# A change to a kernel

A Trainium2 kernel in Tile. Each change is traced through the code before it is run; then its result is given, and at the end why.

## The inputs

From the reference program:

~~~python
kernel_name = 'mk_macaron_d1_jaxref_r4_2dcbd9'
~~~

The reference program's inputs, by name, type and shape:

~~~text
L0_attn_x: float32 [8, 512, 512]
L0_attn_Wq: float32 [512, 1024]
L0_attn_Wk: float32 [512, 256]
L0_attn_Wv: float32 [512, 128]
L0_attn_Wo: float32 [512, 512]
L0_attn_lq1: float32 [16, 32]
L0_attn_lq2: float32 [16, 32]
L0_attn_lk1: float32 [16, 32]
L0_attn_lk2: float32 [16, 32]
L0_attn_rms_w: float32 [32]
L0_ffn_router_w: float32 [512, 16]
L0_ffn_router_b: float32 [16]
L0_ffn_expert_w: float32 [512, 512]
L0_ffn_expert_b: float32 [512]
~~~

## The kernel

This version passes the check below. Parts that the changes do not touch are left out, as marked.

~~~python
from contextlib import ExitStack
import concourse.bass as bass
import concourse.tile as tile
from concourse import mybir
from concourse._compat import with_exitstack
from concourse.masks import make_identity
F32 = mybir.dt.float32
I32 = mybir.dt.int32
AF = mybir.ActivationFunctionType
ALU = mybir.AluOpType
AX = mybir.AxisListType
PSUM = bass.MemoryType.PSUM
P = 128
B, S, E = 8, 512, 512
NT = B * S // P
TPB = S // P
EC = E // P
H, KVH, D = 16, 4, 32
R = H // KVH
NEXP = 16
TOPK = B * S // NEXP
LAM_INIT = 0.8 - 0.6 * 1.0
LN_EPS = 1e-5
RMS_EPS = 1e-8
BIG = 1e30
C_COSQ, C_SINQ, C_COSK, C_SINK = 0, S, 2 * S, 3 * S
C_SWAP = 4 * S
C_BLK = C_SWAP + P
C_LOW = C_BLK + P
C_SEG = C_LOW + P
C_ALL = C_SEG + B
@with_exitstack
def macaron_kernel(
    ctx: ExitStack,
    tc: tile.TileContext,
    x: bass.AP,
    wq: bass.AP,
    wk: bass.AP,
    wv: bass.AP,
    wo: bass.AP,
    lq1: bass.AP,
    lq2: bass.AP,
    lk1: bass.AP,
    lk2: bass.AP,
    rms_w: bass.AP,
    router_w: bass.AP,
    router_b: bass.AP,
    expert_w: bass.AP,
    expert_b: bass.AP,
    consts: bass.AP,
    out: bass.AP,
):
    nc = tc.nc
    xt = x.rearrange("b (i p) e -> b p i e", p=P)
    outt = out.rearrange("b (i p) e -> b p i e", p=P)
    keep = ctx.enter_context(tc.tile_pool(name="keep", bufs=1))
# ... lines 57 to 105 stand in the diff
    neglam = keep.tile([P, H], F32, name="neglam")
    with tc.tile_pool(name="prep", bufs=1) as prep:
        sums = []
        for n, (a, c) in enumerate(((lq1, lk1), (lq2, lk2))):
            ta = prep.tile([P, H, D], F32, name=f"lqt{n}", tag=f"lqt{n}")
            tb = prep.tile([P, H, D], F32, name=f"lkt{n}", tag=f"lkt{n}")
            nc.gpsimd.dma_start(ta, a.partition_broadcast(P))
            nc.gpsimd.dma_start(tb, c.partition_broadcast(P))
            nc.vector.tensor_mul(ta, ta, tb)
            s = prep.tile([P, H], F32, name=f"lsum{n}", tag=f"lsum{n}")
            nc.vector.tensor_reduce(s, ta, AX.X, ALU.add)
            nc.scalar.activation(s, s, AF.Exp)
            sums.append(s)
# ... lines 119 to 125 stand in the diff
            st = pool.tile([P, 6], F32, name=f"st_{tag}_{i}", tag="st")
            nc.vector.bn_stats(st, x_sb[b][:, i, :])
            nc.vector.bn_aggr(mv[:, i, :], st)
        rstd = pool.tile([P, TPB], F32, name=f"rstd_{tag}", tag="rstd")
        nc.scalar.activation(rstd, mv[:, :, 1], AF.Sqrt, bias=ln_eps)
        nc.vector.reciprocal(rstd, rstd)
        return mv, rstd
    def ffn(f: int, last: bool):
        with tc.tile_pool(name=f"ffn_y{f}", bufs=1) as yp, tc.tile_pool(
            name=f"ffn_w{f}", bufs=2
# ... lines 136 to 141 stand in the diff
                mv, rstd = layernorm_stats(wp, b, f"f{f}_{b}")
                for i in range(TPB):
                    n = b * TPB + i
                    xn = wp.tile([P, E], F32, name=f"xn{f}_{n}", tag="xn")
                    nc.vector.tensor_scalar(
                        xn, x_sb[b][:, i, :], mv[:, i, 0:1], rstd[:, i : i + 1],
                        ALU.subtract, ALU.mult,
                    )
                    tp = pt.tile([P, EC, P], F32, name=f"tp{f}_{n}", tag="tp")
                    for c in range(EC):
                        nc.tensor.transpose(tp[:, c, :], xn[:, c * P : (c + 1) * P], ident)
                    xnT = wp.tile([P, EC, P], F32, name=f"xnT{f}_{n}", tag="xnT")
                    nc.scalar.copy(xnT, tp)
                    yps = py.tile([P, E], F32, name=f"yps{f}_{n}", tag="yps")
                    for c in range(EC):
                        nc.tensor.matmul(
                            lg[:, n, :], xnT[:, c, :], rw_sb[:, c, :],
                            start=(c == 0), stop=(c == EC - 1),
                        )
                    for c in range(EC):
                        nc.tensor.matmul(
                            yps, xnT[:, c, :], we_sb[:, c, :],
                            start=(c == 0), stop=(c == EC - 1),
                        )
                    nc.vector.tensor_add(y_sb[b][:, i, :], yps, eb_sb)
            l_sb = yp.tile([P, NT, NEXP], F32, name=f"l{f}", tag="l")
            nc.vector.tensor_tensor(
                l_sb, lg, rb_sb.unsqueeze(1).to_broadcast([P, NT, NEXP]), ALU.add
            )
            mx = yp.tile([P, NT], F32, name=f"mx{f}", tag="mx")
            nc.vector.tensor_reduce(mx, l_sb, AX.X, ALU.max)
            nc.vector.tensor_tensor(
                l_sb, l_sb, mx.unsqueeze(2).to_broadcast([P, NT, NEXP]), ALU.subtract
            )
            nc.scalar.activation(l_sb, l_sb, AF.Exp)
            sm = yp.tile([P, NT], F32, name=f"sm{f}", tag="sm")
            nc.vector.tensor_reduce(sm, l_sb, AX.X, ALU.add)
            nc.vector.reciprocal(sm, sm)
            pr = yp.tile([P, TPB, B, NEXP], F32, name=f"pr{f}", tag="pr")
            nc.vector.tensor_tensor(
                pr.rearrange("p i b n -> p b i n"),
                l_sb.rearrange("p (b i) n -> p b i n", i=TPB),
                sm.rearrange("p (b i) -> p b i", i=TPB).unsqueeze(3).to_broadcast(
                    [P, B, TPB, NEXP]
                ),
                ALU.mult,
            )
            tp = pt.tile([P, TPB, P], F32, name=f"tps{f}", tag="tp")
            for i in range(TPB):
                nc.tensor.transpose(
                    tp[:, i, :], pr[:, i].rearrange("p b n -> p (b n)"), ident
                )
            st = yp.tile([P, S], F32, name=f"sT{f}", tag="sT")
            nc.vector.tensor_copy(st, tp.rearrange("p i t -> p (i t)"))
            thr = yp.tile([P, 1], I32, name=f"thr{f}", tag="thr")
            nc.vector.memset(thr, 0)
            gt = yp.tile([P, S], F32, name=f"gt{f}", tag="gt")
            for bit in range(29, -1, -1):
                cand = wp.tile([P, 1], I32, name=f"cand{f}_{bit}", tag="cand")
                nc.vector.tensor_scalar(cand, thr, 1 << bit, None, ALU.bitwise_or)
                cnt = wp.tile([P, 1], F32, name=f"cnt{f}_{bit}", tag="cnt")
                nc.vector.tensor_scalar(
                    gt, st, cand.bitcast(F32), None, ALU.is_ge, ALU.add, accum_out=cnt
                )
                tot = p1.tile([P, 1], F32, name=f"tot{f}_{bit}", tag="tot")
                nc.tensor.matmul(tot, blk, cnt, start=True, stop=True)
                ge = wp.tile([P, 1], I32, name=f"ge{f}_{bit}", tag="ge")
                nc.vector.tensor_scalar(ge, tot, TOPK - 0.5, None, ALU.is_ge)
                nc.vector.scalar_tensor_tensor(
                    thr, ge, bit, thr, ALU.logical_shift_left, ALU.bitwise_or
                )
            tf = thr.bitcast(F32)
            cg = yp.tile([P, 1], F32, name=f"cg{f}", tag="cg")
            ce = yp.tile([P, 1], F32, name=f"ce{f}", tag="ce")
            eq = yp.tile([P, S], F32, name=f"eq{f}", tag="eq")
            nc.vector.tensor_scalar(gt, st, tf, None, ALU.is_gt, ALU.add, accum_out=cg)
            nc.vector.tensor_scalar(eq, st, tf, None, ALU.is_equal, ALU.add, accum_out=ce)
            tot = p1.tile([P, 1], F32, name=f"tote{f}", tag="tot")
            nc.tensor.matmul(tot, blk, cg, start=True, stop=False)
            nc.tensor.matmul(tot, low, ce, start=False, stop=True)
            need = yp.tile([P, 1], F32, name=f"need{f}", tag="need")
            nc.vector.tensor_scalar(need, tot, -1.0, float(TOPK), ALU.mult, ALU.add)
            rank = yp.tile([P, S], F32, name=f"rank{f}", tag="rank")
            nc.vector.tensor_tensor_scan(rank, eq, eq, 0.0, ALU.add, ALU.max)
            nc.vector.scalar_tensor_tensor(eq, rank, need, eq, ALU.is_le, ALU.mult)
            nc.vector.tensor_add(gt, gt, eq)
            nc.vector.tensor_mul(gt, gt, st)
            cps = p1.tile([P, TPB, B], F32, name=f"cps{f}", tag="tot")
            for i in range(TPB):
                nc.tensor.matmul(
                    cps[:, i, :], gt[:, i * P : (i + 1) * P], seg, start=True, stop=True
                )
            wt = yp.tile([P, TPB, B], F32, name=f"wt{f}", tag="wt")
            nc.vector.tensor_scalar(wt, cps, 0.5, None, ALU.mult)
            for b in range(B):
                for i in range(TPB):
                    nc.vector.scalar_tensor_tensor(
                        x_sb[b][:, i, :], y_sb[b][:, i, :], wt[:, i, b : b + 1],
                        x_sb[b][:, i, :], ALU.mult, ALU.add,
                    )
                if last:
# ... lines 243 to 453 stand in the diff
_OUT = ((B, S, E), "float32")
def _constants():
    import numpy as np
    c = np.zeros((P, C_ALL), np.float32)
    p = np.arange(P)
    theta = (1.0 / np.float32(10000.0) ** (np.arange(0, 2 * D, 2, dtype=np.float32) / np.float32(2 * D))).astype(np.float32)
    ang = np.arange(S, dtype=np.float32)[None, :] * theta[(p % (2 * D)) // 2][:, None]
    cos, sin = np.cos(ang), np.sin(ang)
    sin = np.where(p % 2 == 0, -1.0, 1.0)[:, None].astype(np.float32) * sin
    neg = np.float32(-1.0 / np.sqrt(D))
    c[:, C_COSQ : C_COSQ + S], c[:, C_SINQ : C_SINQ + S] = neg * cos, neg * sin
    c[:, C_COSK : C_COSK + S], c[:, C_SINK : C_SINK + S] = cos, sin
    c[p, C_SWAP + (p ^ 1)] = 1.0
    same = p[:, None] % NEXP == p[None, :] % NEXP
    c[:, C_BLK : C_BLK + P] = same
    c[:, C_LOW : C_LOW + P] = same & (p[:, None] // NEXP < p[None, :] // NEXP)
    c[p, C_SEG + p // NEXP] = 1.0
    return c
def kernel(**inputs):
    import numpy as np
    import concourse.bacc as bacc
    from concourse.bass_utils import run_bass_kernel_spmd
    a = {n: np.asarray(v) for n, v in inputs.items()}
    wq = a["L0_attn_Wq"].reshape(E, 2, 2, R, 2 * D).transpose(0, 1, 3, 2, 4).reshape(E, 2 * H * D)
    wo = a["L0_attn_Wo"].reshape(KVH, R, D, E).transpose(1, 0, 2, 3).reshape(E, E)
    arrays = {
        "x": a["L0_attn_x"],
        "wq": wq,
        "wk": a["L0_attn_Wk"],
        "wv": a["L0_attn_Wv"],
        "wo": wo,
        "lq1": a["L0_attn_lq1"],
        "lq2": a["L0_attn_lq2"],
        "lk1": a["L0_attn_lk1"],
        "lk2": a["L0_attn_lk2"],
        "rms_w": a["L0_attn_rms_w"],
        "router_w": a["L0_ffn_router_w"],
        "router_b": a["L0_ffn_router_b"],
        "expert_w": a["L0_ffn_expert_w"],
        "expert_b": a["L0_ffn_expert_b"],
        "consts": _constants(),
    }
    arrays = {f"in_{n}_dram": np.ascontiguousarray(v) for n, v in arrays.items()}
    nc = bacc.Bacc("TRN2", target_bir_lowering=False, num_devices=1)
    args = [
        nc.dram_tensor(n, v.shape, mybir.dt.from_np(v.dtype), kind="ExternalInput").ap()
        for n, v in arrays.items()
    ]
    args.append(
# ... lines 503 to 508 left out
~~~

## The check

Each version is built for the chip and then run in the instruction-level simulator with its race detector on. The run must end, and the outputs must be finite and agree with the reference within bounds. A version can fail by a data race, a semaphore race, a deadlock, NaN or inf, wrong values, a read of memory that it has not written, or a refusal by the build. The simulator fills memory that was never written with NaN and refuses most reads of bytes that still belong to an earlier tile. Tile gives a tile its slot at its first write; tiles of one tag take their slots in the order in which the code first writes them, while other ready work may be reordered; a deadlock over slots is found when the kernel is built.

## Change 1, to the kernel above

~~~diff
--- before.py
+++ after.py
@@ -57,49 +57,46 @@
     x_sb = [keep.tile([P, TPB, E], F32, name=f"x{b}", tag=f"x{b}") for b in range(B)]
     for b in range(B):
         (nc.sync if b % 2 == 0 else nc.scalar).dma_start(x_sb[b], xt[b])
-    we_sb = keep.tile([P, EC, E], F32, name="we_sb")
     rw_sb = keep.tile([P, EC, NEXP], F32, name="rw_sb")
-    eb_sb = keep.tile([P, E], F32, name="eb_sb")
     rb_sb = keep.tile([P, NEXP], F32, name="rb_sb")
     nc.gpsimd.dma_start(rw_sb, router_w.rearrange("(c p) n -> p c n", p=P))
-    nc.gpsimd.dma_start(we_sb, expert_w.rearrange("(c p) n -> p c n", p=P))
-    nc.gpsimd.dma_start(eb_sb, expert_b.partition_broadcast(P))
     nc.gpsimd.dma_start(rb_sb, router_b.partition_broadcast(P))
-    cst = keep.tile([P, C_ALL], F32, name="cst")
-    nc.gpsimd.dma_start(cst, consts)
-    cosq, sinq = cst[:, C_COSQ : C_COSQ + S], cst[:, C_SINQ : C_SINQ + S]
-    cosk, sink = cst[:, C_COSK : C_COSK + S], cst[:, C_SINK : C_SINK + S]
-    swap = cst[:, C_SWAP : C_SWAP + P]
-    blk = cst[:, C_BLK : C_BLK + P]
-    low = cst[:, C_LOW : C_LOW + P]
-    seg = cst[:, C_SEG : C_SEG + B]
+    cst = keep.tile([P, C_BLK - C_COSK], F32, name="cst")
+    nc.gpsimd.dma_start(cst, consts[:, C_COSK:C_BLK])
+    cosk, sink = cst[:, :S], cst[:, S : 2 * S]
+    swap = cst[:, C_SWAP - C_COSK : C_SWAP - C_COSK + P]
     ident = keep.tile([P, P], F32, name="ident")
     make_identity(nc, ident)
     mpos = keep.tile([P, S], F32, name="mpos")
-    mneg = keep.tile([P, S], F32, name="mneg")
-    for m, fill in ((mpos, BIG), (mneg, -BIG)):
-        nc.gpsimd.memset(m, 0.0)
+    nc.gpsimd.memset(mpos, 0.0)
+    nc.gpsimd.affine_select(
+        out=mpos, in_=mpos, compare_op=ALU.is_ge, fill=BIG, base=S - P, pattern=[[-1, S]],
+        channel_multiplier=1,
+    )
+    hsum = keep.tile([P, 4], F32, name="hsum")
+    nc.gpsimd.memset(hsum, 1.0 / D)
+    for base, mult in ((0, 1), (D - 1, -1)):
         nc.gpsimd.affine_select(
-            out=m,
-            in_=m,
-            compare_op=ALU.is_ge,
-            fill=fill,
-            base=S - P,
-            pattern=[[-1, S]],
-            channel_multiplier=1,
+            out=hsum, in_=hsum, compare_op=ALU.is_ge, fill=0.0, base=base,
+            pattern=[[-D * mult, 4]], channel_multiplier=mult,
         )
+    mhalf = keep.tile([P, 2 * H], F32, name="mhalf")
+    nc.gpsimd.memset(mhalf, -0.5)
     ln_eps = keep.tile([P, 1], F32, name="ln_eps")
     nc.gpsimd.memset(ln_eps, LN_EPS)
-    rms_eps = keep.tile([P, 1], F32, name="rms_eps")
-    nc.gpsimd.memset(rms_eps, RMS_EPS)
     wq_sb = keep.tile([P, EC, 2 * H * D], F32, name="wq_sb")
     wk_sb = keep.tile([P, EC, 2 * KVH * D], F32, name="wk_sb")
     wv_sb = keep.tile([P, EC, KVH * D], F32, name="wv_sb")
-    wo_sb = keep.tile([P, R, E], F32, name="wo_sb")
+    wo_sb = keep.tile([P, 2, 2, E], F32, name="wo_sb")
     nc.gpsimd.dma_start(wk_sb, wk.rearrange("(c p) n -> p c n", p=P))
     nc.gpsimd.dma_start(wv_sb, wv.rearrange("(c p) n -> p c n", p=P))
     nc.gpsimd.dma_start(wq_sb, wq.rearrange("(c p) n -> p c n", p=P))
-    nc.gpsimd.dma_start(wo_sb, wo.rearrange("(r p) n -> p r n", p=P))
+    wo_v = wo.rearrange("(rh rl gp par d) n -> par rh d gp rl n", rh=2, rl=2, gp=2, par=2)
+    for par in range(2):
+        for rh in range(2):
+            p0 = (2 * par + rh) * D
+            for gp in range(2):
+                nc.sync.dma_start(wo_sb[p0 : p0 + D, gp], wo_v[par, rh, :, gp])
     rms_sb = keep.tile([P, 1], F32, name="rms_sb")
     for g in range(KVH):
         nc.gpsimd.dma_start(rms_sb[g * D : (g + 1) * D, :], rms_w.rearrange("(d o) -> d o", o=1))
@@ -119,7 +116,8 @@
         nc.vector.tensor_sub(neglam, sums[1], sums[0])
         nc.vector.tensor_scalar_add(neglam, neglam, -LAM_INIT)
         nc.vector.tensor_scalar(rms_sb, rms_sb, 1.0 - LAM_INIT, None, ALU.mult)
-        nc.vector.tensor_scalar(wo_sb, wo_sb, rms_sb, None, ALU.mult)
+        wo_f = wo_sb.rearrange("p a b n -> p (a b n)")
+        nc.vector.tensor_scalar(wo_f, wo_f, rms_sb, None, ALU.mult)
     def layernorm_stats(pool, b, tag):
         mv = pool.tile([P, TPB, 2], F32, name=f"mv_{tag}", tag="mv")
         for i in range(TPB):
@@ -136,6 +134,14 @@
         ) as wp, tc.tile_pool(name=f"ffn_t{f}", bufs=2, space=PSUM) as pt, tc.tile_pool(
             name=f"ffn_p{f}", bufs=3, space=PSUM
         ) as py, tc.tile_pool(name=f"ffn_1{f}", bufs=1, space=PSUM) as p1:
+            we_sb = yp.tile([P, EC, E], F32, name=f"we{f}", tag="we")
+            eb_sb = yp.tile([P, E], F32, name=f"eb{f}", tag="eb")
+            nc.sync.dma_start(we_sb, expert_w.rearrange("(c p) n -> p c n", p=P))
+            nc.sync.dma_start(eb_sb, expert_b.partition_broadcast(P))
+            sel = yp.tile([P, C_ALL - C_BLK], F32, name=f"sel{f}", tag="sel")
+            nc.sync.dma_start(sel, consts[:, C_BLK:])
+            blk, low = sel[:, :P], sel[:, P : 2 * P]
+            seg = sel[:, C_SEG - C_BLK : C_SEG - C_BLK + B]
             y_sb = [yp.tile([P, TPB, E], F32, name=f"y{f}_{b}", tag=f"y{b}") for b in range(B)]
             lg = p1.tile([P, NT, NEXP], F32, name=f"lg{f}", tag="lg")
             for b in range(B):
@@ -243,211 +249,458 @@
                     (nc.sync if b % 2 == 0 else nc.scalar).dma_start(outt[b], x_sb[b])
     def attention():
         with tc.tile_pool(name="at", bufs=2) as ap, tc.tile_pool(
-            name="at_sc", bufs=2, space=PSUM
-        ) as psc, tc.tile_pool(name="at_t", bufs=3, space=PSUM) as pt, tc.tile_pool(
-            name="at_av", bufs=1, space=PSUM
-        ) as pav:
-            def bank(name):
-                return pt.tile([P, 4, P], F32, name=name, tag="t")
-            def load_tokens(b):
-                mv, rstd = layernorm_stats(ap, b, f"a{b}")
-                hT = ap.tile([P, EC, S], F32, name=f"hT{b}", tag="hT", bufs=1)
+            name="at_sc", bufs=1, space=PSUM
+        ) as psc, tc.tile_pool(name="at_t", bufs=1, space=PSUM) as pt, tc.tile_pool(
+            name="at_m", bufs=2, space=PSUM
+        ) as pm, tc.manual_schedule():
+            QSCALE = -1.0 / float(D) ** 0.5
+            def misc(name):
+                return pm.tile([P, S], F32, name=name, tag="m")
+            def norm_chain(b, st):
+                st["mv"] = ap.tile([P, TPB, 2], F32, name=f"mv{b}", tag="mv")
+                rstd = ap.tile([P, TPB], F32, name=f"rstd{b}", tag="rstd")
+                nmr = ap.tile([P, TPB], F32, name=f"nmr{b}", tag="nmr")
+                st["hT"] = ap.tile([P, EC, S], F32, name=f"hT{b}", tag="hT", bufs=1)
+                mv = st["mv"]
+                def stats(i):
+                    s6 = ap.tile([P, 6], F32, name=f"s6_{b}_{i}", tag="s6")
+                    nc.vector.bn_stats(s6, x_sb[b][:, i, :])
+                    nc.vector.bn_aggr(mv[:, i, :], s6)
+                def scale():
+                    nc.gpsimd.tensor_scalar(rstd, mv[:, :, 1], LN_EPS, None, ALU.add)
+                    nc.gpsimd.tensor_tensor(rstd, rstd, mhalf[:, :TPB], ALU.pow)
+                    nc.gpsimd.tensor_tensor(nmr, mv[:, :, 0], rstd, ALU.mult)
+                    nc.gpsimd.tensor_scalar(nmr, nmr, -1.0, None, ALU.mult)
+                hs = {}
+                def apply(i):
+                    hs[i] = ap.tile([P, E], F32, name=f"h{b}_{i}", tag="h", bufs=1)
+                    nc.gpsimd.tensor_scalar(
+                        hs[i], x_sb[b][:, i, :], rstd[:, i : i + 1], nmr[:, i : i + 1],
+                        ALU.mult, ALU.add,
+                    )
+                ps = {}
+                def turn_pe(i):
+                    ps[i] = misc(f"htp{b}_{i}")
+                    for c in range(EC):
+                        nc.tensor.transpose(
+                            ps[i][:, c * P : (c + 1) * P], hs[i][:, c * P : (c + 1) * P], ident
+                        )
+                def turn_act(i):
+                    nc.scalar.copy(
+                        st["hT"][:, :, i * P : (i + 1) * P],
+                        ps[i].rearrange("p (c t) -> p c t", c=EC),
+                    )
                 for i in range(TPB):
-                    h = ap.tile([P, E], F32, name=f"h{b}_{i}", tag="h")
-                    nc.vector.tensor_scalar(
-                        h, x_sb[b][:, i, :], mv[:, i, 0:1], rstd[:, i : i + 1],
-                        ALU.subtract, ALU.mult,
-                    )
-                    tp = bank(f"htp{b}_{i}")
-                    for c in range(EC):
-                        nc.tensor.transpose(tp[:, c, :], h[:, c * P : (c + 1) * P], ident)
-                    nc.scalar.copy(hT[:, :, i * P : (i + 1) * P], tp)
-                vps = bank(f"vps{b}")
+                    yield dict(DVE=lambda i=i: stats(i), cost=0.8)
+                yield dict(POOL=lambda: (scale(), apply(0)), cost=1.0)
                 for i in range(TPB):
+                    yield dict(
+                        PE=lambda i=i: turn_pe(i), ACT=lambda i=i: turn_act(i),
+                        POOL=(lambda i=i: apply(i + 1)) if i + 1 < TPB else None, cost=1.0,
+                    )
+            def value_chain(b, st):
+                v = ap.tile([P, TPB, KVH * D], F32, name=f"v{b}", tag="v")
+                st["v"] = v
+                ps = {}
+                def pe(h):
+                    ps[h] = misc(f"vps{b}_{h}")
+                    for ii in range(2):
+                        i = 2 * h + ii
+                        for c in range(EC):
+                            nc.tensor.matmul(
+                                ps[h][:, ii * P : (ii + 1) * P],
+                                st["hT"][:, c, i * P : (i + 1) * P], wv_sb[:, c, :],
+                                start=(c == 0), stop=(c == EC - 1),
+                            )
+                def act(h):
+                    nc.scalar.copy(
+                        v[:, 2 * h : 2 * h + 2, :].rearrange("p i d -> p (i d)"),
+                        ps[h][:, : 2 * P],
+                    )
+                for h in range(2):
+                    yield dict(PE=lambda h=h: pe(h), ACT=lambda h=h: act(h), cost=2.0)
+            def rope_chain(b, gp, n, st):
+                name = f"r{b}_{gp}_{n}"
+                c0 = gp * P if n == 0 else (gp * R + n - 1) * P
+                w = wk_sb if n == 0 else wq_sb
+                t = {}
+                def a_pe():
+                    t["ps"] = misc(f"{name}_ps")
                     for c in range(EC):
                         nc.tensor.matmul(
-                            vps[:, i, :], hT[:, c, i * P : (i + 1) * P], wv_sb[:, c, :],
+                            t["ps"], w[:, c, c0 : c0 + P], st["hT"][:, c, :],
                             start=(c == 0), stop=(c == EC - 1),
                         )
-                v = ap.tile([P, TPB, KVH * D], F32, name=f"v{b}", tag="v")
-                nc.scalar.copy(v, vps)
-                return hT, v
-            def rope(hT, w, cos, sin, name, tag, bufs):
-                ps = bank(f"{name}_ps").rearrange("p a t -> p (a t)")
-                for c in range(EC):
-                    nc.tensor.matmul(
-                        ps, w[:, c, :], hT[:, c, :], start=(c == 0), stop=(c == EC - 1)
-                    )
-                raw = ap.tile([P, S], F32, name=f"{name}_raw", tag="raw")
-                nc.scalar.copy(raw, ps)
-                sw = bank(f"{name}_sw").rearrange("p a t -> p (a t)")
-                nc.tensor.matmul(sw, swap, raw, start=True, stop=True)
-                o = ap.tile([P, S], F32, name=name, tag=tag, bufs=bufs)
-                nc.vector.tensor_mul(o, sw, sin)
-                nc.gpsimd.tensor_mul(raw, raw, cos)
-                nc.vector.tensor_add(o, o, raw)
-                return o
-            def project(b, gp, hT):
-                k = rope(hT, wk_sb[:, :, gp * P : (gp + 1) * P], cosk, sink, f"k{b}_{gp}", "k", 3)
-                q = []
-                for r in range(R):
-                    n = gp * R + r
-                    q.append(
-                        rope(hT, wq_sb[:, :, n * P : (n + 1) * P], cosq, sinq,
-                             f"q{b}_{gp}_{r}", "q", 9)
-                    )
-                return k, q
+                def a_act():
+                    t["raw"] = ap.tile([P, S], F32, name=f"{name}_raw", tag="raw")
+                    nc.scalar.activation(
+                        t["raw"], t["ps"], AF.Copy, scale=1.0 if n == 0 else QSCALE
+                    )
+                def b_pe():
+                    t["sw"] = misc(f"{name}_sw")
+                    nc.tensor.matmul(t["sw"], swap, t["raw"], start=True, stop=True)
+                def b_pool():
+                    t["rc"] = ap.tile([P, S], F32, name=f"{name}_rc", tag="rc")
+                    nc.gpsimd.tensor_mul(t["rc"], t["raw"], cosk)
+                def b_dve():
+                    o = ap.tile([P, S], F32, name=name, tag=f"kq{n}")
+                    st["kq"][gp][n] = o
+                    nc.vector.tensor_mul(o, t["sw"], sink)
+                def c_dve():
+                    o = st["kq"][gp][n]
+                    nc.vector.tensor_add(o, o, t["rc"])
+                yield dict(PE=a_pe, ACT=a_act, cost=3.5)
+                yield dict(PE=b_pe, POOL=b_pool, DVE=b_dve, cost=1.2)
+                yield dict(DVE=c_dve, cost=0.6)
+            def finish_chain(b, i, st):
+                name = f"f{b}_{i}"
+                t = {}
+                def a_pool():
+                    aT = st["aT"][i]
+                    t["sq"] = ap.tile([P, 4, P], F32, name=f"{name}_sq", tag="sq", bufs=1)
+                    nc.gpsimd.tensor_mul(t["sq"], aT, aT)
+                    t["u"] = ap.tile([P, H], F32, name=f"{name}_u", tag="u")
+                    z2 = st["z2"][:, i * H : (i + 1) * H]
+                    nc.gpsimd.tensor_tensor(t["u"], z2, z2, ALU.mult)
+                def b_pe():
+                    t["ss"] = misc(f"{name}_ss")
+                    for c in range(4):
+                        nc.tensor.matmul(
+                            t["ss"][:, c * 4 : (c + 1) * 4], t["sq"][:, c, :], hsum,
+                            start=True, stop=True,
+                        )
+                def b_dve():
+                    nc.vector.scalar_tensor_tensor(
+                        t["u"], t["u"], RMS_EPS, t["ss"][:, :H], ALU.mult, ALU.add
+                    )
+                def b_pool():
+                    nc.gpsimd.tensor_tensor(t["u"], t["u"], mhalf[:, :H], ALU.pow)
+                    t["ux"] = ap.tile([P, 4, P], F32, name=f"{name}_ux", tag="sq", bufs=1)
+                    nc.gpsimd.tensor_copy(
+                        t["ux"].rearrange("p c (h d) -> p (c h) d", d=D),
+                        t["u"].unsqueeze(2).to_broadcast([P, H, D]),
+                    )
+                def c_pe():
+                    t["f"] = misc(f"{name}_f")
+                    for c in range(4):
+                        nc.tensor.transpose(
+                            t["f"][:, c * P : (c + 1) * P],
+                            t["ux"][:, c, :], ident,
+                        )
+                def c_dve():
+                    t["an"] = ap.tile([P, 4, P], F32, name=f"{name}_an", tag="sq", bufs=1)
+                    nc.vector.tensor_tensor(
+                        t["an"], st["aT"][i], t["f"].rearrange("p (c q) -> p c q", c=4), ALU.mult
+                    )
+                def d_pe():
+                    t["o"] = misc(f"{name}_o")
+                    for c in range(4):
+                        nc.tensor.matmul(
+                            t["o"], t["an"][:, c, :], wo_sb[:, c // 2, c % 2, :],
+                            start=(c == 0), stop=(c == 3),
+                        )
+                def d_dve():
+                    nc.vector.tensor_add(x_sb[b][:, i, :], x_sb[b][:, i, :], t["o"])
+                yield dict(POOL=a_pool, cost=0.5)
+                yield dict(PE=b_pe, DVE=b_dve, POOL=b_pool, cost=1.0)
+                yield dict(PE=c_pe, DVE=c_dve, cost=1.0)
+                yield dict(PE=d_pe, DVE=d_dve, cost=3.5)
             def scores(u):
-                b, gp, i, par, r, k, q = (u[x] for x in ("b", "gp", "i", "par", "r", "k", "q"))
-                name = f"{b}_{gp}_{i}_{par}_{r}"
-                n = (i + 1) * P
-                sc = psc.tile([P, 2, S], F32, name=f"sc{name}", tag="sc")
-                e = ap.tile([P, 2, S], F32, name=f"e{name}", tag="e", bufs=3)
-                nb = ap.tile([P, 2], F32, name=f"nb{name}", tag="nb", bufs=4)
-                z = ap.tile([P, 2], F32, name=f"z{name}", tag="z", bufs=4)
-                for a in range(2):
-                    d0 = (2 * par + a) * D
-                    nc.tensor.matmul(
-                        sc[:, a, :n], q[r][d0 : d0 + D, i * P : (i + 1) * P],
-                        k[d0 : d0 + D, :n], start=True, stop=True,
-                    )
-                for a in range(2):
-                    nc.vector.tensor_tensor_reduce(
-                        out=e[:, a, :n], in0=sc[:, a, :n], in1=mpos[:, S - n :],
-                        scale=1.0, scalar=3e38, op0=ALU.add, op1=ALU.min,
-                        accum_out=nb[:, a : a + 1],
-                    )
-                    nc.scalar.activation(
-                        e[:, a, :n], e[:, a, :n], AF.Exp, bias=nb[:, a : a + 1], scale=-1.0,
-                        accum_out=z[:, a : a + 1],
-                    )
-                u.update(name=name, n=n, e=e, z=z)
+                i, n, nr, r0 = u["i"], u["n"], u["nr"], u["r0"]
+                kq = u["st"]["kq"][u["gp"]]
+                u["sc"] = [
+                    psc.tile([P, S], F32, name=f"sc{u['id']}_{j}", tag=f"sc{j}")
+                    for j in range(4)
+                ]
+                for r in range(nr):
+                    for j in range(4):
+                        nc.tensor.matmul(
+                            u["sc"][j][:, r * n : (r + 1) * n],
+                            kq[1 + r0 + r][j * D : (j + 1) * D, i * P : (i + 1) * P],
+                            kq[0][j * D : (j + 1) * D, :n], start=True, stop=True,
+                        )
+            def energies(u, js):
+                n, nr = u["n"], u["nr"]
+                if js[0] == 0:
+                    u["e"] = ap.tile([P, 4, S], F32, name=f"e{u['id']}", tag="e")
+                    u["nb"] = ap.tile([P, 4 * R], F32, name=f"nb{u['id']}", tag="nb")
+                    u["z"] = ap.tile([P, 4 * R], F32, name=f"z{u['id']}", tag="z")
+                for j in js:
+                    for r in range(nr):
+                        c = j * nr + r
+                        nc.vector.tensor_tensor_reduce(
+                            out=u["e"][:, j, r * n : (r + 1) * n],
+                            in0=u["sc"][j][:, r * n : (r + 1) * n], in1=mpos[:, S - n :],
+                            scale=1.0, scalar=3e38, op0=ALU.add, op1=ALU.min,
+                            accum_out=u["nb"][:, c : c + 1],
+                        )
+            def exps(u):
+                n, nr = u["n"], u["nr"]
+                for j in range(4):
+                    for r in range(nr):
+                        c = j * nr + r
+                        e = u["e"][:, j, r * n : (r + 1) * n]
+                        nc.scalar.activation(
+                            e, e, AF.Exp, bias=u["nb"][:, c : c + 1], scale=-1.0,
+                            accum_out=u["z"][:, c : c + 1],
+                        )
+            def factors(u):
+                nr = u["nr"]
+                u["rz"] = ap.tile([P, 4 * R], F32, name=f"rz{u['id']}", tag="rz")
+                nc.vector.reciprocal(u["rz"][:, : 4 * nr], u["z"][:, : 4 * nr])
+                u["nrz"] = ap.tile([P, 2, R], F32, name=f"nrz{u['id']}", tag="nrz")
+                rz0 = u["rz"][:, : 4 * nr].rearrange("p (q a r) -> p q a r", q=2, a=2)[:, :, 0, :]
+                nc.vector.tensor_scalar(u["nrz"][:, :, :nr], rz0, -1.0, None, ALU.mult)
+            def weigh(u):
+                n, nr, r0, gp = u["n"], u["nr"], u["r0"], u["gp"]
+                zl = ap.tile([P, 2, R], F32, name=f"zl{u['id']}", tag="zl")
+                z0 = u["z"][:, : 4 * nr].rearrange("p (q a r) -> p q a r", q=2, a=2)[:, :, 0, :]
+                nl = neglam.rearrange("p (g q r) -> p g q r", g=2, q=2)[:, gp, :, r0 : r0 + nr]
+                nc.gpsimd.tensor_tensor(zl[:, :, :nr], z0, nl, ALU.mult)
+                for par in range(2):
+                    j = 2 * par + 1
+                    for r in range(nr):
+                        c = j * nr + r
+                        e = u["e"][:, j, r * n : (r + 1) * n]
+                        nc.gpsimd.tensor_scalar(
+                            e, e, u["rz"][:, c : c + 1], zl[:, par, r : r + 1], ALU.mult, ALU.mult
+                        )
+                    ed = u["e"][:, j, : nr * n].rearrange("p (r n) -> p r n", r=nr)[:, :, n - P :]
+                    nc.gpsimd.affine_select(
+                        out=ed, in_=ed, compare_op=ALU.is_ge, fill=-BIG, base=0,
+                        pattern=[[0, nr], [-1, P]], channel_multiplier=1,
+                    )
             def difference(u):
-                name, n, e, z = (u[x] for x in ("name", "n", "e", "z"))
-                g = 2 * u["gp"] + u["par"]
-                h = g * R + u["r"]
-                rz = ap.tile([P, 2], F32, name=f"rz{name}", tag="rz", bufs=4)
-                nc.vector.reciprocal(rz, z)
-                cf = ap.tile([P, 1], F32, name=f"cf{name}", tag="cf", bufs=4)
-                nc.vector.scalar_tensor_tensor(
-                    cf, z[:, 0:1], neglam[:, h : h + 1], rz[:, 1:2], ALU.mult, ALU.mult
+                n, nr = u["n"], u["nr"]
+                u["t"] = ap.tile([P, 2, S], F32, name=f"t{u['id']}", tag="t")
+                u["nm"] = ap.tile([P, 2, R], F32, name=f"nm{u['id']}", tag="nm")
+                for par in range(2):
+                    for r in range(nr):
+                        s = slice(r * n, (r + 1) * n)
+                        nc.vector.tensor_tensor_reduce(
+                            out=u["t"][:, par, s], in0=u["e"][:, 2 * par, s],
+                            in1=u["e"][:, 2 * par + 1, s],
+                            scale=u["nrz"][:, par, r : r + 1], scalar=3e38,
+                            op0=ALU.add, op1=ALU.min, accum_out=u["nm"][:, par, r : r + 1],
+                        )
+            def exps2(u):
+                n, nr, gp, i = u["n"], u["nr"], u["gp"], u["i"]
+                z2 = u["st"]["z2"]
+                for par in range(2):
+                    for r in range(nr):
+                        rr = u["r0"] + r
+                        col = i * H + (gp * 2 + rr % 2) * 4 + par * 2 + rr // 2
+                        t = u["t"][:, par, r * n : (r + 1) * n]
+                        nc.scalar.activation(
+                            t, t, AF.Exp, bias=u["nm"][:, par, r : r + 1], scale=-1.0,
+                            accum_out=z2[:, col : col + 1],
+                        )
+            def turn_pe(u):
+                n, nr, i = u["n"], u["nr"], u["i"]
+                if u["r0"] == 0:
+                    u["grp"]["eT"] = ap.tile(
+                        [P, 2, i + 1, R, P], F32, name=f"eT{u['id']}", tag=f"eT{i % 2}", bufs=1
+                    )
+                u["tp"] = [
+                    pt.tile([P, S], F32, name=f"tp{u['id']}_{par}", tag=f"tp{par}")
+                    for par in range(2)
+                ]
+                for par in range(2):
+                    for c in range(i + 1):
+                        for r in range(nr):
+                            o = (c * nr + r) * P
+                            nc.tensor.transpose(
+                                u["tp"][par][:, o : o + P],
+                                u["t"][:, par, r * n + c * P : r * n + (c + 1) * P], ident,
+                            )
+            def turn_copy(u, par):
+                nr, r0, i = u["nr"], u["r0"], u["i"]
+                o = u["grp"]["eT"][:, par, :, r0 : r0 + nr, :]
+                s = u["tp"][par][:, : (i + 1) * nr * P].rearrange(
+                    "p (c r t) -> p c r t", c=i + 1, r=nr
                 )
-                t = ap.tile([P, S], F32, name=f"t{name}", tag="t", bufs=3)
-                nc.vector.scalar_tensor_tensor(
-                    t[:, :n], e[:, 1, :n], cf, e[:, 0, :n], ALU.mult, ALU.add
+                if par == 0:
+                    nc.vector.tensor_copy(o, s)
+                else:
+                    nc.scalar.copy(o, s)
+            def values_pe(u):
+                i, gp = u["i"], u["gp"]
+                eT, v = u["grp"]["eT"], u["st"]["v"]
+                av = misc(f"av{u['id']}")
+                u["av"] = av
+                for c in range(i + 1):
+                    for par in range(2):
+                        g = 2 * gp + par
+                        for rh in range(2):
+                            p0 = (2 * par + rh) * D
+                            nc.tensor.matmul(
+                                av[p0 : p0 + D, : 2 * P], v[:, c, g * D : (g + 1) * D],
+                                eT[:, par, c, 2 * rh : 2 * rh + 2, :].rearrange(
+                                    "p r t -> p (r t)"
+                                ),
+                                start=(c == 0), stop=(c == i), tile_position=(0, p0),
+                            )
+            def values_out(u):
+                gp, i = u["gp"], u["i"]
+                if gp == 0:
+                    u["st"]["aT"][i] = ap.tile([P, 4, P], F32, name=f"aT{u['id']}",
+                                               tag=f"aT{i}", bufs=1)
+                nc.vector.tensor_copy(
+                    u["st"]["aT"][i][:, 2 * gp : 2 * gp + 2, :].rearrange("p r t -> p (r t)"),
+                    u["av"][:, : 2 * P],
                 )
-                m = ap.tile([P, 1], F32, name=f"m{name}", tag="m", bufs=4)
-                nc.vector.tensor_tensor_reduce(
-                    out=t[:, :n], in0=t[:, :n], in1=mneg[:, S - n :], scale=1.0, scalar=-3e38,
-                    op0=ALU.add, op1=ALU.max, accum_out=m,
-                )
-                nm = ap.tile([P, 1], F32, name=f"nm{name}", tag="nm", bufs=4)
-                nc.vector.scalar_tensor_tensor(nm, m, -1.0, rz[:, 0:1], ALU.mult, ALU.mult)
-                col = u["i"] * H + u["r"] * KVH + g
-                nc.scalar.activation(
-                    t[:, :n], t[:, :n], AF.Exp, bias=nm, scale=rz[:, 0:1],
-                    accum_out=u["z2"][:, col : col + 1],
-                )
-                u.update(e2=t)
-            def turn(u):
-                name, i, r, e2 = (u[x] for x in ("name", "i", "r", "e2"))
-                g = 2 * u["gp"] + u["par"]
-                tp = bank(f"tp{name}")
-                for c in range(i + 1):
-                    nc.tensor.transpose(tp[:, c, :], e2[:, c * P : (c + 1) * P], ident)
-                if r == 0:
-                    eT = ap.tile([P, TPB, R, P], F32, name=f"eT{name}", tag="eT")
-                    u["group"]["eT"] = eT
-                eT = u["group"]["eT"]
-                nc.scalar.copy(eT[:, : i + 1, r, :], tp[:, : i + 1, :])
-                if r < R - 1:
-                    return
-                pair = u["pair"]
-                if u["par"] == 0:
-                    pair["av"] = pav.tile([P, S], F32, name=f"av{name}", tag="av")
-                av = pair["av"]
-                for c in range(i + 1):
-                    nc.tensor.matmul(
-                        av[g * D : (g + 1) * D, :], u["v"][:, c, g * D : (g + 1) * D],
-                        eT[:, c].rearrange("p r t -> p (r t)"),
-                        start=(c == 0), stop=(c == i),
-                    )
-                if u["par"] == 1:
-                    p0 = 2 * u["gp"] * D
-                    nc.vector.tensor_copy(
-                        u["aT"][p0 : p0 + 2 * D, i, :], av[p0 : p0 + 2 * D, :]
-                    )
-            def finish(b, aT, z2):
-                a_sb = aT.rearrange("p i (h d) -> p i h d", d=D)
-                ss = ap.tile([P, TPB * H], F32, name=f"ss{b}", tag="ss", bufs=1)
-                for i in range(TPB):
-                    tp = bank(f"atp{b}_{i}")
-                    for r in range(R):
-                        nc.tensor.transpose(tp[:, r, :], aT[:, i, r * P : (r + 1) * P], ident)
-                    nc.scalar.copy(a_sb[:, i].rearrange("p h d -> p (h d)"),
-                                   tp.rearrange("p r t -> p (r t)"))
-                    sq = ap.tile([P, H, D], F32, name=f"sq{b}_{i}", tag="h")
-                    nc.gpsimd.tensor_mul(sq, a_sb[:, i], a_sb[:, i])
-                    nc.vector.tensor_reduce(ss[:, i * H : (i + 1) * H], sq, AX.X, ALU.add)
-                rz2 = ap.tile([P, TPB * H], F32, name=f"rz2_{b}", tag="rz2", bufs=1)
-                nc.vector.reciprocal(rz2, z2)
-                nc.vector.tensor_mul(ss, ss, rz2)
-                nc.vector.tensor_mul(ss, ss, rz2)
-                nc.scalar.activation(ss, ss, AF.Sqrt, bias=rms_eps, scale=1.0 / D)
-                nc.vector.reciprocal(ss, ss)
-                nc.vector.tensor_mul(ss, ss, rz2)
-                for i in range(TPB):
-                    nc.vector.tensor_tensor(
-                        a_sb[:, i], a_sb[:, i],
-                        ss[:, i * H : (i + 1) * H].unsqueeze(2).to_broadcast([P, H, D]),
-                        ALU.mult,
-                    )
-                    af = a_sb[:, i].rearrange("p h d -> p (h d)")
-                    tp = bank(f"otp{b}_{i}")
-                    for r in range(R):
-                        nc.tensor.transpose(tp[:, r, :], af[:, r * P : (r + 1) * P], ident)
-                    anT = ap.tile([P, R, P], F32, name=f"anT{b}_{i}", tag="raw")
-                    nc.scalar.copy(anT, tp)
-                    ops = bank(f"ops{b}_{i}").rearrange("p a t -> p (a t)")
-                    for r in range(R):
-                        nc.tensor.matmul(
-                            ops, anT[:, r, :], wo_sb[:, r, :], start=(r == 0), stop=(r == R - 1)
-                        )
-                    nc.vector.tensor_add(x_sb[b][:, i, :], x_sb[b][:, i, :], ops)
-            late, later = [], []
-            def step(u):
+            def run(item, skip=()):
+                for eng in ("PE", "ACT", "DVE", "POOL"):
+                    if eng not in skip and item.get(eng):
+                        item[eng]()
+            def new_batch(b):
+                return dict(kq=[{}, {}])
+            sts = {0: new_batch(0)}
+            for ch in (norm_chain(0, sts[0]), value_chain(0, sts[0]),
+                       *(rope_chain(0, 0, n, sts[0]) for n in range(R + 1))):
+                for it in ch:
+                    run(it)
+            blocks = []
+            phases = []
+            for b in range(B):
+                for gp in range(2):
+                    first = len(blocks)
+                    for i in range(TPB):
+                        nr = (4, 2, 1, 1)[i]
+                        grp = {}
+                        for r0 in range(0, R, nr):
+                            blocks.append(dict(
+                                id=f"{b}_{gp}_{i}_{r0}", b=b, gp=gp, i=i, n=(i + 1) * P, nr=nr,
+                                r0=r0, grp=grp, last=(r0 + nr == R), phase=2 * b + gp,
+                                k=len(blocks),
+                            ))
+                    phases.append((first, len(blocks)))
+            done = {}
+            def chains(ph):
+                b, gp = divmod(ph, 2)
+                if gp == 0:
+                    for n in range(R + 1):
+                        yield None, rope_chain(b, 1, n, sts[b])
+                        if b > 0 and n in (1, 3):
+                            yield (b - 1, 1, 2 + n // 2), finish_chain(b - 1, 2 + n // 2, sts[b - 1])
+                else:
+                    if b + 1 < B:
+                        sts[b + 1] = new_batch(b + 1)
+                        yield None, norm_chain(b + 1, sts[b + 1])
+                    yield (b, 1, 0), finish_chain(b, 0, sts[b])
+                    if b + 1 < B:
+                        yield "wait", value_chain(b + 1, sts[b + 1])
+                        for n in range(R + 1):
+                            yield None, rope_chain(b + 1, 0, n, sts[b + 1])
+                            if n == 1:
+                                yield (b, 1, 1), finish_chain(b, 1, sts[b])
+                    else:
+                        yield (b, 1, 1), finish_chain(b, 1, sts[b])
+            class Side:
+                def __init__(self, ph):
+                    self.todo = [(need, list(ch)) for need, ch in chains(ph)]
+                    self.total = sum(it["cost"] for _, ch in self.todo for it in ch)
+                    self.spent = 0.0
+                    self.turn = 0
+                def next(self, not_from=None):
+                    ok, norms = [], False
+                    for need, ch in self.todo:
+                        if need == "wait" and ok:
+                            break
+                        if need is None or need == "wait" or need in done:
+                            if need in done:
+                                if norms:
+                                    continue
+                                norms = True
+                            ok.append(ch)
+                        if len(ok) == 2 or need == "wait":
+                            break
+                    if not ok:
+                        return None
+                    self.turn += 1
+                    ch = ok[self.turn % len(ok)]
+                    if ch is not_from:
+                        return None
+                    it = ch.pop(0)
+                    self.todo = [x for x in self.todo if x[1]]
+                    self.spent += it["cost"]
+                    return it, ch
+            def take(side, until, most=99):
+                items, ch = [], None
+                while side.todo and len(items) < most and side.spent < until * side.total - 1e-6:
+                    got = side.next(ch if most < 99 else None)
+                    if got is None:
+                        break
+                    it, ch = got
+                    items.append(it)
+                return items
+            K = len(blocks)
+            side = None
+            for k in range(K + 4):
+                u = blocks[k] if k < K else None
+                get = lambda d: blocks[k - d] if 0 <= k - d < K else None
+                u1, u2, u3 = get(1), get(2), get(3)
+                if u is not None and (k == 0 or blocks[k - 1]["phase"] != u["phase"]):
+                    if u["gp"] == 0:
+                        st = sts[u["b"]]
+                        st["aT"] = {}
+                        st["z2"] = ap.tile([P, TPB * H], F32, name=f"z2_{u['b']}", tag="z2")
+                    side = Side(u["phase"])
+                    lo, hi = phases[u["phase"]]
+                    tot = sum(blocks[m]["nr"] * blocks[m]["n"] + 400 * blocks[m]["nr"]
+                              for m in range(lo, hi - 1))
+                    acc = 0.0
                 if u is not None:
+                    u["st"] = sts[u["b"]]
+                if k == 0:
                     scores(u)
-                if later:
-                    turn(later.pop(0))
-                if late:
-                    w = late.pop(0)
-                    difference(w)
-                    later.append(w)
                 if u is not None:
-                    late.append(u)
-            hT, v = load_tokens(0)
-            first = project(0, 0, hT)
-            for b in range(B):
-                aT = ap.tile([P, TPB, S], F32, name=f"aT{b}", tag="aT", bufs=1)
-                z2 = ap.tile([P, TPB * H], F32, name=f"z2_{b}", tag="z2")
-                for gp in range(2):
-                    if gp == 1:
-                        first = project(b, 1, hT)
-                    k, q = first
-                    for i in range(TPB):
-                        pair = {}
-                        for par in range(2):
-                            group = {}
-                            for r in range(R):
-                                step(dict(b=b, gp=gp, i=i, par=par, r=r, k=k, q=q, v=v, aT=aT,
-                                          z2=z2, pair=pair, group=group))
-                step(None)
-                step(None)
-                if b + 1 < B:
-                    hT, v = load_tokens(b + 1)
-                    first = project(b + 1, 0, hT)
-                finish(b, aT, z2)
+                    w = u["nr"] * u["n"] + 400 * u["nr"]
+                    half, full = (acc + w / 2) / tot, (acc + w) / tot
+                    acc += w
+                else:
+                    half = full = 2.0
+                if u3 is not None and u3["last"]:
+                    values_pe(u3)
+                change = k + 1 < K and blocks[k + 1]["phase"] != u["phase"]
+                f1 = [] if change else take(side, half, 1 if u3 is not None and u3["last"] else 2)
+                for it in f1:
+                    if it.get("PE"):
+                        it["PE"]()
+                if u2 is not None:
+                    exps2(u2)
+                if u is not None:
+                    energies(u, (0, 1))
+                if u1 is not None:
+                    factors(u1)
+                    weigh(u1)
+                if u is not None:
+                    energies(u, (2, 3))
+                if u2 is not None:
+                    turn_pe(u2)
+                if k + 1 < K:
+                    blocks[k + 1]["st"] = sts[blocks[k + 1]["b"]]
+                    if change:
+                        for it in take(side, 2.0):
+                            run(it)
+                    scores(blocks[k + 1])
+                if u is not None:
+                    exps(u)
+                if u3 is not None and u3["last"]:
+                    values_out(u3)
+                    done[(u3["b"], u3["gp"], u3["i"])] = k
+                if u2 is not None:
+                    turn_copy(u2, 0)
+                    turn_copy(u2, 1)
+                for it in f1:
+                    run(it, skip=("PE",))
+                for it in take(side, full):
+                    run(it)
+                if u1 is not None:
+                    difference(u1)
+            for i in (2, 3):
+                for it in finish_chain(B - 1, i, sts[B - 1]):
+                    run(it)
     ffn(0, False)
     attention()
     ffn(1, True)
~~~

### Trace

1. The hunks in order.
- Hunk 1 (`keep`): `we_sb`, `eb_sb`, `mneg` and `rms_eps` leave; `cst` shrinks to columns 1024..2175; `hsum` [128,4] and `mhalf` are new; `wo_sb` becomes [128,2,2,512], loaded by 8 sync DMAs.
- Hunk 2: the rms scaling runs on the flattened `wo_sb`.
- Hunk 3 (`ffn`): `we_sb`, `eb_sb` and `sel` are loaded per call into `yp`.
- Hunk 4: `attention` is rewritten under `tc.manual_schedule()`. PSUM tags are `sc0..3` (1 slot each), `tp0..1` (1 each), `m` (2). New SBUF tags include `sq` (bufs=1), `eT0/1`, `aT0..3`, `kq0..4`.

2. Constants. `C_COSK`=512·2=1024, `C_SWAP`=2048, `C_BLK`=2176. `cst` is 1152 wide and `swap` is [1024:1152]. `sel` is 264 wide and `seg` is [256:264]. All slices are in range. `QSCALE` on `raw` replaces the scaled `cosq`/`sinq` tables, and rope is linear, so the product is unchanged.

3. PSUM: 4+2+2 = 8 banks, the full count. Do the four row tiles of `scores` share a bank? Row tile j writes `sc{j}`, a bank of its own, and r·n+n ≤ 512 holds for (nr,n) = (4,128), (2,256), (1,384), (1,512). In `values_pe` the four groups write partitions p0 = 0, 32, 64, 96 of `av`. The Trainium skill, "PSUM — Partial Sum Buffer", states that groups in different quadrants of a bank are independent, so the interleaved `start=(c == 0)` is sound.

4. SBUF during attention, bytes per partition.
- `keep`: x 65536, rw 256, rb 64, cst 4608, ident 512, mpos 2048, hsum 32, mhalf 128, ln_eps 32, wq 16384, wk 4096, wv 2048, wo 8192, rms 32, neglam 64; total 104032.
- `ap`: hT 8192, h 2048, v 4096, raw 4096, rc 4096, kq 20480, sq 2048, e 16384, t 8192, eT0 12288, eT1 16384, aT 8192, z2 512; total 107008. Small tags: mv 64, rstd 64, nmr 64, s6 64, u 128, nb 128, z 128, rz 128, nrz 64, zl 64, nm 64 = 960; total 107968.
- Sum 212000 against about 208 KiB: about 800 bytes remain. The Trainium skill, "SBUF — State Buffer", gives that limit only as approximate, so this fits narrowly.
- `ffn` gains 11296 bytes while `keep` loses more than that.

5. Head layout. `wo` rows run (r, g, d) with r = 2rh+rl, g = 2gp+par, which is the split in `wo_v`. `av` has partition (par, rh, d) and columns (rl, t), so `aT` chunk c = 2gp+rl meets `wo_sb[:, c // 2, c % 2, :]`. The `z2` column `(gp*2 + rr%2)*4 + par*2 + rr//2` equals c·4+h with h the 32-partition block, the order `hsum` gives `ss`. `hsum` keeps p−32h ≥ 0 and 31−p+32h ≥ 0. `neglam` viewed (g q r) gives head gp·8+par·4+r = g·R+r. The indices agree throughout.

6. Arithmetic. `weigh` forms e1·rz1·z0·neglam and fills the masked diagonal with −1e30. `difference` forms (e0+e1)·(−rz0) with its minimum, and `exps2` gives exp(min − t), 0 at masked places. `finish_chain` uses (ss/D + eps·z2²)^−0.5, equal to the old rms of a/z2 with the 1/z2 folded in. Whether `ALU.pow` is legal on GPSIMD, and whether `scale` of `tensor_tensor_reduce` takes a pointer, the Trainium skill does not say; both stay open.

7. Tag `sq`, one slot, three tiles per chain: `sq`, `ux`, `an`. Inside one chain `sq` is read by `b_pe` before `ux` is written, and `ux` by `c_pe` before `an`. Can two chains interleave? In `next`, `if norms: continue` admits one finish chain at a time, the first in `todo`. In a gp=1 phase (b,1,0) is done at local k=3 and (b,1,1) at local 5, so list order holds. In a gp=0 phase (b−1,1,2) is done before the phase starts, and (b−1,1,3) at local 2. The chains stay serial.

8. Tag `m`, two slots, with the split of `f1`: PE parts are issued early and consumers late. With `u3["last"]`, `av` plus one item make two live tiles. Otherwise two items from different chains (`if ch is not_from: return None`) make two. Items from `take(side, full)` run whole, after those consumers. At a `change`, `take(side, 2.0)` runs before `values_out(u3)`; is `av` open then? The change is at local 10, u3 is local 7, the first i=3 block (locals: 0; 1–2; 3–6; 7–10), with r0=0 and not last. No `av` is held.

9. Tag `hT`, one slot. `hT{b+1}` is written in phase (b,1); its predecessor's last readers, the gp=1 ropes, were drained at the change of phase (b,0). `"wait"` holds `value_chain` and the ropes until the norm chain is empty and (b,1,0) is finished, since `ok` is non-empty until then. Can `v{b+1}` or `kq` overrun? Both have two slots: `v{b−1}` was last read at local 2 of (b,0), and `kq{n}` alternates per phase. Tag `h`: `apply(i+1)` is the POOL part of the item whose PE part reads `hs[i]`, issued earlier.

10. Tag `aT{i}`, one slot. `aT0` of batch b+1 is written at local 3 of (b+1,0), after finish(b,0) and finish(b,1) were drained. `aT2` is written by `values_out` at k=9 and `aT3` at local 2 of the next phase. Is finish(b−1,2) issued before k=9? Costs total 5·5.3+12 = 38.5. Weights: 2112, 1312·2, 784·4, 912·3, `tot` = 10608. After k=8, `full` = 9696/10608 = 0.914, a spend of at least 35.2; at most 3.3 remains. finish(2) stands third in the list, and its last item alone costs 3.5, so it is issued. finish(3) ends in an item of 3.5 too, so it is issued by then as well.

11. `st["aT"] = {}` touches only the new batch's dict; the tail blocks keep their own `st`. `z2` has two slots, and `z2{b−1}` is read last in phase (b,0). Tag `eT`: the i=2 group is first written by `turn_copy` at k=5, after `values_pe` of i=0 at k=3; i=3 at k=9, after i=1 at k=5. `eT1` of the next phase is written at local 3, after `values_pe` at local 2.

12. Tags `e`, `z`, `t`, two slots. `e` of block k is written at k, and block k−2's last reader `difference` was issued at the end of k−1. `sc{j}` of k+1 follows `energies(u)`. `tp` is copied in the same trip. For k ≥ K `take` is called on the last `side` with `full` = 2.0; `take` ends on `None` or an empty list. The tail runs finish(7,2) and (7,3) after `values_out` at k = K+2.

13. Weighing. Indices, arithmetic and slot order close. The open risks are a build refusal: about 800 bytes of SBUF margin, then GPSIMD `pow` and the pointer `scale`. The riskiest access is the shared one-slot `sq` tag, closed by `if norms: continue`. The forecast is a pass.

Verdict before the run: it passes the check (chance of passing: 66 in 100).

### Result

The version passed the check. It also gave the right result on a Trainium2 chip.

## Why change 1 passed

A near version deadlocked:

~~~text
DeadlockException: Deadlock detected!
Tile aT1_3029 (needed by I-3388, InstTensorCopy from kernel.py::545) is waiting for a slot of tag 'aT' of pool 'at' (bufs=1); all of that tag's slots are held by aT0_1416.
Tile r1_1_3_ps_3393 (needed by I-3394, InstMatmult from kernel.py::330) is waiting for a slot of tag 'm' of pool 'at_m' (bufs=2); all of that tag's slots are held by av1_0_0_0_3328, f0_2_f_3333.
If the tiles on a line above must be live at the same time, raise bufs= for their tag or give some of them another tag.
  line 756, in kernel: with tile.TileContext(nc) as tc:
~~~

From that version to this one:

~~~diff
--- before.py
+++ after.py
@@ -355,7 +355,7 @@
             def finish_chain(b, i, st):
                 name = f"f{b}_{i}"
-                aT = st["aT"][:, i]
                 t = {}
                 def a_pool():
+                    aT = st["aT"][i]
                     t["sq"] = ap.tile([P, 4, P], F32, name=f"{name}_sq", tag="sq", bufs=1)
                     nc.gpsimd.tensor_mul(t["sq"], aT, aT)
@@ -391,5 +391,5 @@
                     t["an"] = ap.tile([P, 4, P], F32, name=f"{name}_an", tag="sq", bufs=1)
                     nc.vector.tensor_tensor(
-                        t["an"], aT, t["f"].rearrange("p (c q) -> p c q", c=4), ALU.mult
+                        t["an"], st["aT"][i], t["f"].rearrange("p (c q) -> p c q", c=4), ALU.mult
                     )
                 def d_pe():
@@ -543,6 +543,9 @@
             def values_out(u):
                 gp, i = u["gp"], u["i"]
+                if gp == 0:
+                    u["st"]["aT"][i] = ap.tile([P, 4, P], F32, name=f"aT{u['id']}",
+                                               tag=f"aT{i}", bufs=1)
                 nc.vector.tensor_copy(
-                    u["st"]["aT"][:, i, 2 * gp : 2 * gp + 2, :].rearrange("p r t -> p (r t)"),
+                    u["st"]["aT"][i][:, 2 * gp : 2 * gp + 2, :].rearrange("p r t -> p (r t)"),
                     u["av"][:, : 2 * P],
                 )
@@ -641,6 +644,5 @@
                     if u["gp"] == 0:
                         st = sts[u["b"]]
-                        st["aT"] = ap.tile([P, TPB, 4, P], F32, name=f"aT{u['b']}", tag="aT",
-                                           bufs=1)
+                        st["aT"] = {}
                         st["z2"] = ap.tile([P, TPB * H], F32, name=f"z2_{u['b']}", tag="z2")
                     side = Side(u["phase"])
~~~

The weakest place is the reuse of the attention-output buffer across batches. `chains` defers `finish_chain(b - 1, 2 + n // 2, ...)` into the next batch's gp=0 phase, so blocks 2 and 3 of batch b−1 are still read after batch b starts writing.

The near version held all four blocks in one tile, `tag="aT"`, `bufs=1`. The first `tensor_copy` of `values_out` in batch 1 (I-3388, `aT1_3029`) needed the slot held by `aT0_1416`, whose readers in batch 0's deferred chains were unfinished. The copy's source `av1_0_0_0_3328` kept one `m` slot. `f0_2_f_3333` kept the other until `c_dve`, a VectorE instruction likely queued behind the stalled copy. `r1_1_3_ps_3393` then had no `m` slot.

The rule comes from the message: tiles that must be live together need more `bufs` or different tags.

This version uses `tag=f"aT{i}", bufs=1`, one slot per token block. `aT0` and `aT1` of batch b wait only on chains drained in phase (b−1,1). `aT2` is first written at local trip 9. By then `take(side, full)` has spent at least 9696/10608·38.5 = 35.19, so at most 3.31 remains, less than the 3.5 of the chain's last item. `aT3` is written after trip 10, with the chain that reads the old one issued. The deferral in `chains` stands unchanged in the passing kernel; the per-block tags protect it.

The trace in hindsight. Step 10 decided it: it dated the `aT2` and `aT3` writes against the deferred finish chains, and 38.5, 10608, 9696 and 35.2 recount correctly.

Step 4 holds in "ffn gains 11296 bytes while keep loses more than that". `keep` drops 8192+2048+5152+2048+32 = 17472 and adds 32+128, a net 17312, which exceeds 8192+2048+1056 = 11296.

Step 9 is false where it says that `"wait"` holds `value_chain` and the ropes until (b,1,0) is finished. While (b,1,0) is not in `done`, its chain is not put into `ok`, so an empty norm chain alone opens `"wait"`. In a gp=1 phase with a next batch the side work totals 50.7, and `full` at local 0 is 2112/10608, a spend of at least 10.09, so the norm chain (8.2) ends and `value_chain` starts at local 0, before (b,1,0) is done at local 3. The order that `hT` needs still holds, because `value_chain` and the ropes wait for the norm chain.

The build and the chip run settle the doubts left open: the SBUF margin of about 800 bytes, GPSIMD `ALU.pow`, and the pointer `scale`. Step 4's limit was approximate. Step 13 ranked `sq` as riskiest; the near version's deadlock points to `aT`.

To carry over. When a hand-ordered pipeline defers one batch's finishing work into the next batch's phase, check for every `bufs=1` tag that the old tile's last reader is issued before the new tile's first write, and note which PSUM slots a stalled write would keep held.
